# A change to a kernel

A Trainium2 kernel in Tile. Each change is traced through the code before it is run; then its result is given, and at the end why.

## The inputs

From the reference program:

~~~python
kernel_name = 'mk_perceiver_d2_seqx_r4_3895b4'
~~~

The reference program's inputs, by name, type and shape:

~~~text
x: float32 [64, 32, 256]
ctx_1024: float32 [64, 257, 256]
mask_SxS2_ik1: int32 [32, 257]
L0_xattn_Wq: float32 [256, 256]
L0_xattn_bq: float32 [256]
L0_xattn_Wk: float32 [256, 256]
L0_xattn_bk: float32 [256]
L0_xattn_Wv: float32 [256, 256]
L0_xattn_bv: float32 [256]
L0_attn_ln1_g: float32 [256]
L0_attn_ln1_b: float32 [256]
L0_attn_ln2_g: float32 [256]
L0_attn_ln2_b: float32 [256]
L0_attn_time_decay: float32 [256]
L0_attn_time_first: float32 [256]
L0_attn_tm_k: float32 [1, 1, 256]
L0_attn_tm_v: float32 [1, 1, 256]
L0_attn_tm_r: float32 [1, 1, 256]
L0_attn_Wk: float32 [256, 256]
L0_attn_Wv: float32 [256, 256]
L0_attn_Wr: float32 [256, 256]
L0_attn_Wo: float32 [256, 256]
L0_attn_cm_k: float32 [1, 1, 256]
L0_attn_cm_r: float32 [1, 1, 256]
L0_attn_Wck: float32 [1024, 256]
L0_attn_Wcr: float32 [256, 256]
L0_attn_Wcv: float32 [256, 1024]
L0_ffn_Wg: float32 [256, 8]
L0_ffn_We: float32 [8, 256, 256]
L0_ffn_be: float32 [8, 256]
L1_xattn_wq: float32 [256, 256]
L1_xattn_wk: float32 [128, 256]
L1_xattn_wv: float32 [128, 256]
L1_xattn_wo: float32 [256, 256]
L1_xattn_ln_gamma: float32 [256]
L1_xattn_ln_beta: float32 [256]
L1_attn_in_proj_w: float32 [1024, 256]
L1_attn_in_proj_b: float32 [1024]
L1_attn_conv_w: float32 [512, 1, 4]
L1_attn_conv_b: float32 [512]
L1_attn_x_proj_w: float32 [33, 512]
L1_attn_x_proj_b: float32 [33]
L1_attn_A_log: float32 [512, 16]
L1_attn_D: float32 [512]
L1_attn_out_proj_w: float32 [256, 512]
L1_attn_out_proj_b: float32 [256]
L1_attn_ln_gamma: float32 [256]
L1_attn_ln_beta: float32 [256]
L1_ffn_gate_w: float32 [8, 256]
L1_ffn_gate_b: float32 [8]
L1_ffn_rms_w: float32 [8]
L1_ffn_w1: float32 [8, 256, 512]
L1_ffn_b1: float32 [8, 512]
L1_ffn_w2: float32 [8, 512, 256]
L1_ffn_b2: float32 [8, 256]
~~~

## The kernel

This version passes the check below. Parts that the changes do not touch are left out, as marked.

~~~python
from contextlib import ExitStack
import concourse.bass as bass
import concourse.tile as tile
from concourse import mybir
from concourse.masks import make_identity
from concourse._compat import with_exitstack
F32 = mybir.dt.float32
BF16 = mybir.dt.bfloat16
I32 = mybir.dt.int32
AF = mybir.ActivationFunctionType
ALU = mybir.AluOpType
AX = mybir.AxisListType
P = 128
NB, T, S, D = 64, 32, 257, 256
NTOK = NB * T
NT = NTOK // P
NBLK = 4
BT = NTOK // NBLK
NEG = -1.0e9
BIG = -1.0e38
MAGIC = 12582912.0
LN_EPS = 1e-5
RMS_EPS = 1e-6
F32_EPS = 1.1920928955078125e-07
_CHAN = [
# ... lines 26 to 34 left out
CHAN_AT, _n = {}, 0
for _name, _k in _CHAN:
    CHAN_AT[_name] = _n
    _n += _k
NCHAN = _n
class Ctx:
    pass
def _consts(k):
    nc, c = k.nc, k.const
    k.ident = c.tile([P, P], F32, name="ident", tag="ident")
    make_identity(nc, k.ident)
    k.identb = c.tile([P, P], BF16, name="identb", tag="identb")
    nc.vector.tensor_copy(k.identb, k.ident)
    k.ones = c.tile([P, P], F32, name="ones", tag="ones")
    nc.gpsimd.memset(k.ones, 1.0)
    k.eps = {}
    for j, e in enumerate((LN_EPS, RMS_EPS, F32_EPS)):
        k.eps[e] = c.tile([P, 1], F32, name=f"eps{j}", tag=f"eps{j}")
        nc.gpsimd.memset(k.eps[e], e)
    k.bmask = c.tile([P, 4], F32, name="bmask", tag="bmask")
    nc.vector.tensor_reduce(k.bmask, k.ident.rearrange("p (j n) -> p j n", n=32), AX.X, ALU.add)
    k.chan = c.tile([P, NCHAN], F32, name="chan", tag="chan")
    nc.scalar.dma_start(k.chan, k.i["chan"])
def _chan(k, name, j=0):
    at = CHAN_AT[name] + j
    return k.chan[:, at : at + 1]
def _rsqrt(k, out, in_, scale, eps):
    n = in_.shape[0]
    k.nc.scalar.activation(out, in_, AF.Sqrt, bias=k.eps[eps][:n], scale=scale)
    k.nc.vector.reciprocal(out, out)
def _stats(k, tiles, tag):
    nc = k.nc
    mv = k.small.tile([P, 4, 2], F32, name="mv", tag=f"mv{tag}")
    for j, t in enumerate(tiles):
        st = k.small.tile([P, 6], F32, name="st", tag="st")
        nc.vector.bn_stats(st, t)
        nc.vector.bn_aggr(mv[:, j, :], st)
    rstd = k.small.tile([P, 4], F32, name="rstd", tag=f"rstd{tag}")
    _rsqrt(k, rstd, mv[:, :, 1], 1.0, LN_EPS)
    return mv, rstd
def _norm(k, out, x, mv, rstd, j):
    k.nc.vector.tensor_scalar(out, x, mv[:, j, 0:1], rstd[:, j : j + 1], ALU.subtract, ALU.mult)
def _to_channels(k, tiles, evac):
    for c in range(2):
        ps = k.psa.tile([P, BT], F32, name="tps", tag="a")
        for j, t in enumerate(tiles):
            k.nc.tensor.transpose(ps[:, j * P : (j + 1) * P], t[:, c * P : (c + 1) * P], k.ident)
        evac(c, ps)
def _load_w(k, pool, name, nk, n, eng=None):
    t = pool.tile([P, nk, n], F32, name=f"w_{name}", tag=f"w_{name}")
    (eng or k.nc.sync).dma_start(t, k.i[name].rearrange("(k p) n -> p k n", p=P))
    return t
def stage0(k):
    nc, i = k.nc, k.i
    with ExitStack() as es:
        w = es.enter_context(k.tc.tile_pool(name="w0", bufs=1))
        blk = es.enter_context(k.tc.tile_pool(name="blk0", bufs=2))
        ld = es.enter_context(k.tc.tile_pool(name="ld0", bufs=2))
        wk = es.enter_context(k.tc.tile_pool(name="wk0", bufs=2))
# ... lines 94 to 96 left out
        bv = w.tile([1, D], F32, name="bv", tag="bv")
        nc.scalar.dma_start(bv, i["L0_xattn_bv"])
        mask = w.tile([P, S], I32, name="mask", tag="mask")
        for j in range(4):
            nc.scalar.dma_start(mask[32 * j : 32 * j + 32, :], i["mask_SxS2_ik1"])
        off = w.tile([P, S], I32, name="off", tag="off")
        nc.vector.tensor_scalar(off, mask, 0.0, None, ALU.is_equal)
        neg = w.tile([P, S], F32, name="neg", tag="neg")
        nc.gpsimd.memset(neg, NEG)
        for b in range(NBLK):
# ... lines 107 to 109 left out
            for j in range(4):
                t = wk.tile([P, D], F32, name="xn", tag="xn", bufs=4)
                _norm(k, t, xs[j], mv, rstd, j)
                xn.append(t)
            xnT = blk.tile([P, 2, BT], F32, name="xnT", tag="xnT", bufs=1)
            _to_channels(k, xn, lambda c, ps: nc.scalar.copy(xnT[:, c, :], ps))
            qT = blk.tile([P, 2, BT], F32, name="qT", tag="qT", bufs=1)
            for o in range(2):
                ps = k.psa.tile([P, BT], F32, name="qps", tag="a")
# ... lines 119 to 121 left out
            qk = blk.tile([P, 2, BT], F32, name="qk", tag="qk")
            for d in range(2):
                ps = k.psa.tile([P, BT], F32, name="qkps", tag="a")
# ... lines 125 to 127 left out
            qb = k.small.tile([P, 4], F32, name="qb", tag="qb")
            ps = k.psb.tile([P, 4], F32, name="qbps", tag="b")
# ... lines 130 to 136 left out
            for j in range(4):
                g = 4 * b + j
                cT = ld.tile([P, 4, 2, S], F32, name="cT", tag="cT")
                nc.sync.dma_start(cT, i["ctxT"][g])
                cn = ld.tile([P, 4, 2, D], F32, name="cn", tag="cn")
                for e in range(4):
                    nc.sync.dma_start(cn[:, e], i["ctx"][4 * g + e, 0 : 2 * P, :].rearrange("(m p) d -> p m d", p=P))
                cl = ld.tile([4, D], F32, name="cl", tag="cl")
                nc.sync.dma_start(cl, i["ctx"][4 * g : 4 * g + 4, 2 * P, :])
                _quant_ctx(k, cn.rearrange("p e m d -> p (e m) d"), 8, P, k.cq[:, 8 * g : 8 * g + 8, :], k.cdq[:, 8 * g : 8 * g + 8], wk)
                sc = k.psa.tile([P, S], F32, name="sc", tag="a")
                for e in range(4):
                    r = slice(32 * e, 32 * e + 32)
                    for c in range(2):
                        nc.tensor.matmul(
# ... lines 152 to 154 left out
                s = wk.tile([P, S], F32, name="s", tag="s")
                nc.vector.tensor_scalar(s, sc, qb[:, j : j + 1], None, ALU.add)
                nc.vector.copy_predicated(s, off, neg)
                nm = k.small.tile([P, 1], F32, name="nm", tag="nm")
                nc.vector.tensor_reduce(nm, s, AX.X, ALU.max, negate=True)
                sm = k.small.tile([P, 1], F32, name="sm", tag="sm")
                p = wk.tile([P, S], F32, name="p", tag="p")
                nc.scalar.activation(p, s, AF.Exp, bias=nm, accum_out=sm)
                rs = k.small.tile([P, 1], F32, name="rs", tag="rs")
                nc.vector.reciprocal(rs, sm)
                pl = k.small.tile([P, 4], F32, name="pl", tag="pl")
                nc.vector.tensor_scalar(pl, k.bmask, p[:, 2 * P : 2 * P + 1], None, ALU.mult)
                pt_ps = k.psb.tile([P, 3, P], F32, name="pt_ps", tag="b")
                for m in range(2):
                    nc.tensor.transpose(pt_ps[:, m, :], p[:, m * P : (m + 1) * P], k.ident)
                nc.tensor.transpose(pt_ps[0:4, 2, :], pl, k.ident)
                pt = wk.tile([P, 3, P], F32, name="pt", tag="pt")
                nc.scalar.copy(pt[:, 0:2, :], pt_ps[:, 0:2, :])
                nc.scalar.copy(pt[0:4, 2, :], pt_ps[0:4, 2, :])
                av_ps = k.psb.tile([P, D], F32, name="av_ps", tag="b")
                nc.tensor.matmul(av_ps, pt[0:4, 2, :], cl, start=True, stop=False, skip_group_check=True)
                for m in range(2):
                    for e in range(4):
                        r = slice(32 * e, 32 * e + 32)
                        nc.tensor.matmul(av_ps[r, :], pt[:, m, r], cn[:, e, m, :], start=False, stop=m == 1, skip_group_check=True)
                av = wk.tile([P, D], F32, name="av", tag="av")
                nc.scalar.activation(av, av_ps, AF.Copy, scale=rs)
                avT_ps = k.psb.tile([P, 2, P], F32, name="avT_ps", tag="b")
                for c in range(2):
                    nc.tensor.transpose(avT_ps[:, c, :], av[:, c * P : (c + 1) * P], k.ident)
                avT = wk.tile([P, 2, P], F32, name="avT", tag="avT")
                nc.scalar.copy(avT, avT_ps)
                o_ps = k.psb.tile([P, D], F32, name="o_ps", tag="b")
                for c in range(2):
# ... lines 189 to 191 left out
def _quant_ctx(k, src, nt, n, ints, dq, pool):
    nc = k.nc
    ss = k.small.tile([P, 8], F32, name="ss", tag="q_ss")
    for t in range(nt):
        junk = pool.tile([P, D], F32, name="junk", tag="junk", bufs=1)
        nc.scalar.activation(junk[:n], src[:, t, :], AF.Square, accum_out=ss[:n, t : t + 1])
    rr = k.small.tile([P, 8], F32, name="rr", tag="q_rr")
    _rsqrt(k, rr[:n, :nt], ss[:n, :nt], 1.0 / D, RMS_EPS)
    _quant_tail(k, src, nt, n, rr, ints, dq, pool)
def _quant_tail(k, src, nt, n, rr, ints, dq, pool):
    nc = k.nc
    am = k.small.tile([P, 8], F32, name="am", tag="q_am")
    nc.vector.tensor_reduce(am[:n, :nt], src, AX.X, ALU.max, apply_absolute_value=True)
    nc.vector.tensor_tensor(am[:n, :nt], am[:n, :nt], rr[:n, :nt], ALU.mult)
    nc.vector.tensor_scalar(am[:n, :nt], am[:n, :nt], 1e-5, None, ALU.max)
    nc.vector.tensor_scalar(dq, am[:n, :nt], 1.0 / 127.0, None, ALU.mult)
    sc = k.small.tile([P, 8], F32, name="qsc", tag="q_sc")
    nc.vector.reciprocal(sc[:n, :nt], am[:n, :nt])
    nc.vector.tensor_scalar(sc[:n, :nt], sc[:n, :nt], 127.0, None, ALU.mult)
    nc.vector.tensor_tensor(sc[:n, :nt], sc[:n, :nt], rr[:n, :nt], ALU.mult)
    r = pool.tile([P, nt, D], F32, name="r", tag="q_r", bufs=1)
    for t in range(nt):
        nc.vector.tensor_scalar(r[:n, t, :], src[:, t, :], sc[:n, t : t + 1], MAGIC, ALU.mult, ALU.add)
    nc.vector.tensor_scalar(ints, r[:n], MAGIC, 127.0, ALU.subtract, ALU.min)
def _shift_mix(k, pool, hT, names):
    nc = k.nc
    d = pool.tile([P, 2, 16, T], F32, name="d", tag="u")
    nc.vector.tensor_tensor(
        d.rearrange("p c b t -> p (c b) t"),
        hT[:, :, :, 1:].rearrange("p c b t -> p (c b) t"),
        hT[:, :, :, 0:T].rearrange("p c b t -> p (c b) t"),
        ALU.subtract,
    )
    outs = []
    for n in names:
        o = pool.tile([P, 2, 16, T], F32, name="mix", tag="u")
        for c in range(2):
            nc.vector.scalar_tensor_tensor(o[:, c], d[:, c], _chan(k, n, c), hT[:, c, :, 0:T], ALU.mult, ALU.add)
        outs.append(o.rearrange("p c b t -> p c (b t)"))
    return outs
def stage1(k):
    nc, i = k.nc, k.i
    with ExitStack() as es:
        w = es.enter_context(k.tc.tile_pool(name="w1", bufs=1))
        u = es.enter_context(k.tc.tile_pool(name="u1", bufs=9))
        wk = es.enter_context(k.tc.tile_pool(name="wk1", bufs=1))
        wT = {n: _load_w(k, w, f"L0_attn_W{n}T", 2, D) for n in ("k", "v", "r", "o", "cr")}
        wck = _load_w(k, w, "L0_attn_WckT", 2, 4 * D)
        wcv = _load_w(k, w, "L0_attn_WcvT", 8, D)
        wdec = w.tile([P, 2], F32, name="wdec", tag="wdec")
        at = CHAN_AT["L0_attn_time_decay"]
        nc.scalar.activation(wdec, k.chan[:, at : at + 2], AF.Exp)
        nc.vector.tensor_scalar(wdec, wdec, -1.0, None, ALU.mult)
        wt = w.tile([P, 2, 16, T + 1], F32, name="wt", tag="wt")
        nc.gpsimd.memset(wt, BIG)
        for c in range(2):
            nc.vector.tensor_copy(wt[:, c, :, 1:], wdec[:, c : c + 1].unsqueeze(2).to_broadcast([P, 16, T]))
        def padded(name, fill):
            t = w.tile([P, 2, 16, T + 1], F32, name=name, tag=name)
            nc.gpsimd.memset(t, fill)
            return t
        hT, kp = padded("hT", 0.0), padded("kp", BIG)
        e1b, e2b, e2bv, vp = (padded(n, 0.0) for n in ("e1b", "e2b", "e2bv", "vp"))
        def seq(t):
            return t.rearrange("p c b t -> p (c b t)")
        def cur(t):
            return t[:, :, :, 1:].rearrange("p c b t -> p (c b) t")
        def prev(t):
            return t[:, :, :, 0:T].rearrange("p c b t -> p (c b) t")
        def flat(t):
            return t.rearrange("p c b t -> p (c b) t")
        def new(name="u"):
            return u.tile([P, 2, 16, T], F32, name=name, tag="u")
        def new_p(name):
            return u.tile([P, 2, 16, T + 1], F32, name=name, tag="u")
        def project(wname, xT, evac):
            for o in range(2):
                ps = k.psa.tile([P, BT], F32, name="prj", tag="a")
                for c in range(2):
                    nc.tensor.matmul(ps, wT[wname][:, c, o * P : (o + 1) * P], xT[:, c, :], start=c == 0, stop=c == 1)
                evac(o, ps)
        def norm_to(xs, scales, g, b):
            def evac(c, ps):
                nc.scalar.activation(
                    hT[:, c, :, 1:], ps.rearrange("p (b t) -> p b t", t=T), AF.Identity,
                    bias=_chan(k, b, c), scale=_chan(k, g, c),
                )
            hn = []
            for j in range(4):
                t = wk.tile([P, D], F32, name="hn", tag="hn", bufs=4)
                nc.vector.tensor_scalar(t, xs[j], scales[0][:, j, 0:1], scales[1][:, j : j + 1], ALU.subtract, ALU.mult)
                hn.append(t)
            _to_channels(k, hn, evac)
        for b in range(NBLK):
            xs = k.x[4 * b : 4 * b + 4]
            mv, rstd = _stats(k, xs, "1")
            xn = []
            for j in range(4):
                t = wk.tile([P, D], F32, name="xn", tag="xn", bufs=6)
                _norm(k, t, xs[j], mv, rstd, j)
                xn.append(t)
            r2 = k.small.tile([P, 4], F32, name="r2", tag="r2")
            nc.vector.tensor_tensor(r2, rstd, rstd, ALU.mult)
            nc.vector.tensor_tensor(r2, r2, mv[:, :, 1], ALU.mult)
            _rsqrt(k, r2, r2, 1.0, LN_EPS)
            nc.vector.tensor_tensor(r2, r2, rstd, ALU.mult)
            norm_to(xs, (mv, r2), "L0_attn_ln1_g", "L0_attn_ln1_b")
            xk, xv, xr = _shift_mix(k, u, hT, ["L0_attn_tm_k", "L0_attn_tm_v", "L0_attn_tm_r"])
            def seqs(ps):
                return ps.rearrange("p (b t) -> p b t", t=T)
            project("k", xk, lambda o, ps: nc.scalar.copy(kp[:, o, :, 1:], seqs(ps)))
            project("v", xv, lambda o, ps: nc.scalar.copy(vp[:, o, :, 1:], seqs(ps)))
            sr = new("sr")
            project("r", xr, lambda o, ps: nc.scalar.activation(sr[:, o], seqs(ps), AF.Sigmoid))
            pp = new_p("pp")
            nc.vector.tensor_tensor_scan(seq(pp), seq(wt), seq(kp), BIG, ALU.add, ALU.max)
            t1 = new("t1")
            nc.vector.tensor_tensor(flat(t1), prev(pp), cur(wt), ALU.add)
            nc.vector.tensor_tensor(flat(t1), flat(t1), cur(pp), ALU.subtract)
            nc.scalar.activation(cur(e1b), flat(t1), AF.Exp)
            t2 = new("t2")
            nc.gpsimd.tensor_tensor(flat(t2), cur(kp), cur(pp), ALU.subtract)
            nc.scalar.activation(cur(e2b), flat(t2), AF.Exp)
            nc.gpsimd.tensor_tensor(cur(e2bv), cur(e2b), cur(vp), ALU.mult)
            aa, bb = new_p("aa"), new_p("bb")
            nc.vector.tensor_tensor_scan(seq(aa), seq(e1b), seq(e2bv), 0.0, ALU.mult, ALU.add)
            nc.vector.tensor_tensor_scan(seq(bb), seq(e1b), seq(e2b), 0.0, ALU.mult, ALU.add)
            p, e1, e2 = new("p"), new("e1"), new("e2")
            for c in range(2):
                uc = _chan(k, "L0_attn_time_first", c)
                nc.vector.scalar_tensor_tensor(p[:, c], kp[:, c, :, 1:], uc, pp[:, c, :, 0:T], ALU.add, ALU.max)
                nc.vector.scalar_tensor_tensor(e2[:, c], kp[:, c, :, 1:], uc, p[:, c], ALU.add, ALU.subtract)
            nc.gpsimd.tensor_tensor(flat(e1), prev(pp), flat(p), ALU.subtract)
            nc.scalar.activation(e2, e2, AF.Exp)
            nc.scalar.activation(e1, e1, AF.Exp)
            num, den = new("num"), new("den")
            nc.vector.tensor_tensor(flat(den), flat(e1), prev(bb), ALU.mult)
            nc.vector.tensor_tensor(flat(den), flat(den), flat(e2), ALU.add)
            nc.vector.reciprocal(flat(den), flat(den))
            nc.gpsimd.tensor_tensor(flat(e2), flat(e2), cur(vp), ALU.mult)
            nc.vector.tensor_tensor(flat(num), flat(e1), prev(aa), ALU.mult)
            nc.vector.tensor_tensor(flat(num), flat(num), flat(e2), ALU.add)
            nc.gpsimd.tensor_tensor(flat(sr), flat(sr), flat(den), ALU.mult)
            nc.vector.tensor_tensor(flat(num), flat(num), flat(sr), ALU.mult)
            rw = num.rearrange("p c b t -> p c (b t)")
            for j in range(4):
                ps = k.psb.tile([P, D], F32, name="wo", tag="b")
                for c in range(2):
                    nc.tensor.matmul(ps, rw[:, c, j * P : (j + 1) * P], wT["o"][:, c, :], start=c == 0, stop=c == 1)
                nc.vector.tensor_tensor(xn[j], ps, xn[j], ALU.add)
                nc.gpsimd.tensor_tensor(xs[j], xs[j], xn[j], ALU.add)
            mv2, rstd2 = _stats(k, xn, "1b")
            norm_to(xn, (mv2, rstd2), "L0_attn_ln2_g", "L0_attn_ln2_b")
            xk, xr = _shift_mix(k, u, hT, ["L0_attn_cm_k", "L0_attn_cm_r"])
            kk = wk.tile([P, 8, BT], F32, name="kk", tag="kk")
            for h in range(8):
                ps = k.psa.tile([P, BT], F32, name="ck", tag="a")
                for c in range(2):
                    nc.tensor.matmul(ps, wck[:, c, h * P : (h + 1) * P], xk[:, c, :], start=c == 0, stop=c == 1)
                nc.scalar.activation(kk[:, h, :], ps, AF.Relu)
                nc.gpsimd.tensor_tensor(kk[:, h, :], kk[:, h, :], kk[:, h, :], ALU.mult)
            for j in range(4):
                r = slice(j * P, (j + 1) * P)
                ps = k.psb.tile([P, D], F32, name="cr", tag="b")
                for c in range(2):
                    nc.tensor.matmul(ps, xr[:, c, r], wT["cr"][:, c, :], start=c == 0, stop=c == 1)
                sg = wk.tile([P, D], F32, name="sg", tag="sg", bufs=2)
                nc.scalar.activation(sg, ps, AF.Sigmoid)
                ps2 = k.psb.tile([P, D], F32, name="cv", tag="b")
                for h in range(8):
                    nc.tensor.matmul(ps2, kk[:, h, r], wcv[:, h, :], start=h == 0, stop=h == 7)
                nc.vector.tensor_tensor(sg, ps2, sg, ALU.mult)
                nc.gpsimd.tensor_tensor(xs[j], xs[j], sg, ALU.add)
def stage2(k):
    nc, i = k.nc, k.i
    E = 8
    with ExitStack() as es:
        w = es.enter_context(k.tc.tile_pool(name="w2", bufs=1))
        wk = es.enter_context(k.tc.tile_pool(name="wk2", bufs=2))
        wg = _load_w(k, w, "L0_ffn_Wg", 2, E)
        we = w.tile([P, 2, E, D], F32, name="we", tag="we")
        for c in range(2):
            nc.sync.dma_start(we[:, c], i["L0_ffn_We"][:, c * P : (c + 1) * P, :].rearrange("e p d -> p e d"))
        be = w.tile([E, D], F32, name="be", tag="be")
        nc.scalar.dma_start(be, i["L0_ffn_be"])
        before = w.tile([P, E, E], F32, name="before", tag="before")
        nc.gpsimd.memset(before, 0.0)
        for e in range(1, E):
            nc.gpsimd.memset(before[:, e, 0:e], 1.0)
        for b in range(NBLK):
            xs = k.x[4 * b : 4 * b + 4]
            mv, rstd = _stats(k, xs, "2")
            xn = []
            for j in range(4):
                t = wk.tile([P, D], F32, name="xn", tag="xn", bufs=8)
                _norm(k, t, xs[j], mv, rstd, j)
                xn.append(t)
            xT = wk.tile([P, 2, BT], F32, name="xT", tag="xT")
            _to_channels(k, xn, lambda c, ps: nc.scalar.copy(xT[:, c, :], ps))
            lg = k.psb.tile([P, 4, E], F32, name="lg", tag="b")
            for j in range(4):
                for c in range(2):
                    nc.tensor.matmul(lg[:, j, :], xT[:, c, j * P : (j + 1) * P], wg[:, c, :], start=c == 0, stop=c == 1)
            def rows(name):
                return k.small.tile([P, 4], F32, name=name, tag=name)
            def over(t):
                return t.unsqueeze(2).to_broadcast([P, 4, E])
            mx, sm = rows("mx"), rows("sm")
            pr = wk.tile([P, 4, E], F32, name="pr", tag="pr")
            nc.vector.tensor_reduce(mx, lg, AX.X, ALU.max)
            nc.vector.tensor_tensor(pr, lg, over(mx), ALU.subtract)
            nc.scalar.activation(pr, pr, AF.Exp)
            nc.vector.tensor_reduce(sm, pr, AX.X, ALU.add)
            nc.vector.reciprocal(sm, sm)
            nc.vector.tensor_tensor(pr, pr, over(sm), ALU.mult)
            mine = pr.unsqueeze(3).to_broadcast([P, 4, E, E])
            other = pr.unsqueeze(2).to_broadcast([P, 4, E, E])
            gt = wk.tile([P, 4, E, E], F32, name="gt", tag="gt")
            eq = wk.tile([P, 4, E, E], F32, name="eq", tag="eq")
            nc.vector.tensor_tensor(gt, other, mine, ALU.is_gt)
            nc.vector.tensor_tensor(eq, other, mine, ALU.is_equal)
            nc.vector.tensor_tensor(eq, eq, before.unsqueeze(1).to_broadcast([P, 4, E, E]), ALU.mult)
            nc.vector.tensor_tensor(gt, gt, eq, ALU.add)
            rank = wk.tile([P, 4, E], F32, name="rank", tag="rank")
            nc.vector.tensor_reduce(rank, gt, AX.X, ALU.add)
            nc.vector.tensor_scalar(rank, rank, 2.0, None, ALU.is_lt)
            nc.vector.tensor_tensor(pr, pr, rank, ALU.mult)
            nc.vector.tensor_reduce(sm, pr, AX.X, ALU.add)
            nc.vector.reciprocal(sm, sm)
            nc.vector.tensor_tensor(pr, pr, over(sm), ALU.mult)
            gT_ps = k.psb.tile([P, BT], F32, name="gT_ps", tag="b")
            for j in range(4):
                nc.tensor.transpose(gT_ps[0:E, j * P : (j + 1) * P], pr[:, j, :], k.ident)
            gT = wk.tile([E, BT], F32, name="gT", tag="gT")
            nc.scalar.copy(gT, gT_ps[0:E, :])
            for j in range(4):
                r = slice(j * P, (j + 1) * P)
                ps = k.psb.tile([P, D], F32, name="beps", tag="b")
                nc.tensor.matmul(ps, gT[:, r], be, start=True, stop=True)
                nc.vector.tensor_tensor(xs[j], ps, xs[j], ALU.add)
                for e in range(0, E, 2):
                    ps = k.psa.tile([P, 2, D], F32, name="weps", tag="a")
                    for c in range(2):
                        nc.tensor.matmul(ps, xT[:, c, r], we[:, c, e : e + 2, :], start=c == 0, stop=c == 1)
                    for f in range(2):
                        nc.vector.scalar_tensor_tensor(
                            xs[j], ps[:, f, :], pr[:, j, e + f : e + f + 1], xs[j], ALU.mult, ALU.add
                        )
def _weights_quant(k, w, wk):
# ... lines 441 to 443 left out
    for n in ("L1_xattn_wqT", "L1_xattn_wkvT", "L1_xattn_woT"):
        raw[n] = wk.tile([P, 2, D], F32, name=f"raw_{n}", tag="raw", bufs=3)
        nc.sync.dma_start(raw[n], i[n].rearrange("(k p) n -> p k n", p=P))
    sums = wk.tile([P, 4], F32, name="wsums", tag="wsums")
    for j, (_, n, lo, hi) in enumerate(parts):
        nc.vector.tensor_reduce(sums[:, j : j + 1], raw[n][:, :, lo:hi], AX.XY, ALU.add, apply_absolute_value=True)
    tot = k.psb.tile([P, 4], F32, name="wtot", tag="b")
    nc.tensor.matmul(tot, k.ones, sums, start=True, stop=True)
    mw = w.tile([P, 4], F32, name="mw", tag="mw")
    for j, (_, n, lo, hi) in enumerate(parts):
        nc.vector.tensor_scalar(mw[:, j : j + 1], tot[:, j : j + 1], 1.0 / ((hi - lo) * D), 1e-5, ALU.mult, ALU.max)
    sc = wk.tile([P, 4], F32, name="wsc", tag="wsc")
    nc.vector.reciprocal(sc, mw)
    wb = {n: w.tile([P, 2, D], BF16, name=f"b_{n}", tag=f"b_{n}") for n in raw}
    for j, (_, n, lo, hi) in enumerate(parts):
        r = wk.tile([P, 2, D], F32, name="wr", tag="wr")[:, :, 0 : hi - lo]
# ... lines 460 to 463 left out
def stage3(k):
    nc, i = k.nc, k.i
    with ExitStack() as es:
        w = es.enter_context(k.tc.tile_pool(name="w3", bufs=1))
        wk = es.enter_context(k.tc.tile_pool(name="wk3", bufs=2))
        wq, wkv, wo, mw = _weights_quant(k, w, wk)
        gamma = w.tile([P, D], F32, name="gamma", tag="gamma")
        beta = w.tile([P, D], F32, name="beta", tag="beta")
        nc.scalar.dma_start(gamma, i["L1_xattn_ln_gamma"].partition_broadcast(P))
        nc.scalar.dma_start(beta, i["L1_xattn_ln_beta"].partition_broadcast(P))
        half = w.tile([P, 2], F32, name="half", tag="half")
        nc.vector.tensor_reduce(half, k.ident.rearrange("p (i l d) -> p l i d", l=2, d=16), AX.XY, ALU.add)
        diag = w.tile([4, 4, 32], F32, name="diag", tag="diag")
        nc.vector.tensor_copy(diag, k.ident[0:4, 0:4].unsqueeze(2).to_broadcast([4, 4, 32]))
        pick = w.tile([NB, NB, 4], F32, name="pick", tag="pick")
        nc.vector.tensor_copy(pick, k.ident[0:NB, 0:NB].unsqueeze(2).to_broadcast([NB, NB, 4]))
        qsc = w.tile([P, 1], F32, name="qsc", tag="qsc")
        nc.vector.tensor_tensor(qsc, mw[:, 0:1], mw[:, 1:2], ALU.mult)
        nc.vector.tensor_scalar(qsc, qsc, 0.25, None, ALU.mult)
        last = w.tile([NB, 1, D], F32, name="last", tag="last")
        nc.sync.dma_start(last[:, 0, :], i["ctx"][:, 2 * P, :])
        lq = w.tile([NB, 1, D], BF16, name="lq", tag="lq")
        ldq = w.tile([NB, 1], F32, name="ldq", tag="ldq")
        _quant_ctx(k, last, 1, NB, lq, ldq, wk)
        lqT_ps = k.psb.tile([P, 2, NB], BF16, name="lqT_ps", tag="b")
        for c in range(2):
            nc.tensor.transpose(lqT_ps[:, c, :], lq[:, 0, c * P : (c + 1) * P], k.identb[0:NB, 0:NB])
        lqT = w.tile([P, 2, NB], BF16, name="lqT", tag="lqT")
        nc.scalar.copy(lqT, lqT_ps)
        lkv_ps = k.psb.tile([NB, D], F32, name="lkv_ps", tag="b")
        for c in range(2):
            nc.tensor.matmul(lkv_ps, lqT[:, c, :], wkv[:, c, :], start=c == 0, stop=c == 1)
        lkv = w.tile([NB, D], F32, name="lkv", tag="lkv")
        nc.vector.tensor_scalar(lkv, lkv_ps, ldq, None, ALU.mult)
        lkT_ps = k.psb.tile([P, NB], F32, name="lkT_ps", tag="b")
        nc.tensor.transpose(lkT_ps, lkv[:, 0:P], k.ident[0:NB, 0:NB])
        lkT = w.tile([P, NB], F32, name="lkT", tag="lkT")
        nc.scalar.copy(lkT, lkT_ps)
        for b in range(NBLK):
            xs = k.x[4 * b : 4 * b + 4]
            mv, rstd = _stats(k, xs, "3")
            xn = wk.tile([P, 4, D], F32, name="xn", tag="xn")
            for j in range(4):
                _norm(k, xn[:, j, :], xs[j], mv, rstd, j)
            rr = k.small.tile([P, 8], F32, name="rr", tag="q_rr")
# ... lines 509 to 511 left out
            xq = wk.tile([P, 4, D], BF16, name="xq", tag="xq")
            dq = k.small.tile([P, 4], F32, name="dq", tag="dq")
            _quant_tail(k, xn, 4, P, rr, xq, dq, wk)
            nc.vector.tensor_scalar(dq, dq, qsc, None, ALU.mult)
            o4 = wk.tile([P, 4, 4, 2, 2, 16], F32, name="o4", tag="o4")
            for j in range(4):
                g = 4 * b + j
                xqT_ps = k.psb.tile([P, 2, P], BF16, name="xqT_ps", tag="b")
                for c in range(2):
                    nc.tensor.transpose(xqT_ps[:, c, :], xq[:, j, c * P : (c + 1) * P], k.identb)
                xqT = wk.tile([P, 2, P], BF16, name="xqT", tag="xqT")
                nc.scalar.copy(xqT, xqT_ps)
                q_ps = k.psb.tile([P, D], F32, name="q_ps", tag="b")
                for c in range(2):
                    nc.tensor.matmul(q_ps, xqT[:, c, :], wq[:, c, :], start=c == 0, stop=c == 1)
                q = wk.tile([P, D], F32, name="q", tag="q")
                nc.vector.tensor_scalar(q, q_ps, dq[:, j : j + 1], None, ALU.mult)
                qT_ps = k.psb.tile([P, 2, 4, T], F32, name="qT_ps", tag="b")
                for h in range(2):
                    nc.tensor.transpose(qT_ps[:, h].rearrange("p e n -> p (e n)"), q[:, h * P : (h + 1) * P], k.ident)
                qm = wk.tile([P, 4, 2, 2, T], F32, name="qm", tag="qm")
# ... lines 533 to 536 left out
                kT = wk.tile([P, 4, S], F32, name="kT", tag="kT")
                kv = wk.tile([P, 4, 2, D], F32, name="kv", tag="kv")
                for e in range(4):
                    cqT_ps = k.psb.tile([P, 2, 2, P], BF16, name="cqT_ps", tag="b")
# ... lines 541 to 543 left out
                    cqT = wk.tile([P, 2, 2, P], BF16, name="cqT", tag="cqT")
                    nc.scalar.copy(cqT, cqT_ps)
                    for m in range(2):
                        kv_ps = k.psb.tile([P, D], F32, name="kv_ps", tag="b")
# ... lines 548 to 551 left out
                    kT_ps = k.psb.tile([P, 2, P], F32, name="kT_ps", tag="b")
# ... lines 553 to 556 left out
                vl_ps = k.psb.tile([4, 4, P], F32, name="vl_ps", tag="b")
                for e in range(4):
                    nc.tensor.matmul(vl_ps[:, e, :], pick[:, 4 * g + e, :], lkv[:, P : 2 * P], start=True, stop=True)
                vl = wk.tile([4, 4, P], F32, name="vl", tag="vl")
# ... lines 561 to 563 left out
                for e in range(4):
                    p = wk.tile([P, 4, S], F32, name="p", tag="p")
                    nm = k.small.tile([P, 4], F32, name="nm", tag="nm3")
                    sm = k.small.tile([P, 4], F32, name="sm", tag="sm3")
                    for h in range(4):
                        r = slice(32 * h, 32 * h + 32)
                        sc = k.psa.tile([P, S], F32, name="sc", tag="a")
# ... lines 571 to 573 left out
                    rs = k.small.tile([P, 4], F32, name="rs", tag="rs3")
                    nc.vector.reciprocal(rs, sm)
                    nc.vector.tensor_scalar(rs, rs, mw[:, 2:3], None, ALU.mult)
                    pt = wk.tile([P, 2, 4, P], F32, name="pt", tag="pt")
                    for m in range(2):
                        pt_ps = k.psa.tile([P, 4, P], F32, name="pt_ps", tag="a")
# ... lines 580 to 582 left out
                    pl_ps = k.psb.tile([4, P], F32, name="pl_ps", tag="b")
                    nc.tensor.transpose(pl_ps, p[:, :, 2 * P], k.ident)
                    pl = wk.tile([4, P], F32, name="pl", tag="pl")
                    nc.scalar.copy(pl, pl_ps)
                    o_ps = k.psb.tile([P, 4, 2, 16], F32, name="o_ps", tag="b")
# ... lines 588 to 605 left out
            y = wk.tile([P, 4, D], F32, name="y", tag="xn")
# ... lines 607 to 610 left out
            yq = wk.tile([P, 4, D], BF16, name="yq", tag="xq")
            dy = k.small.tile([P, 4], F32, name="dy", tag="dq")
            _quant_ctx(k, y, 4, P, yq, dy, wk)
            nc.vector.tensor_scalar(dy, dy, mw[:, 3:4], None, ALU.mult)
            for j in range(4):
                yqT_ps = k.psb.tile([P, 2, P], BF16, name="yqT_ps", tag="b")
                for c in range(2):
                    nc.tensor.transpose(yqT_ps[:, c, :], yq[:, j, c * P : (c + 1) * P], k.identb)
                yqT = wk.tile([P, 2, P], BF16, name="yqT", tag="xqT")
                nc.scalar.copy(yqT, yqT_ps)
                ps = k.psb.tile([P, D], F32, name="wo_ps", tag="b")
# ... lines 622 to 624 left out
def stage4(k):
    nc, i = k.nc, k.i
    N, C = 16, 4
    with ExitStack() as es:
        w = es.enter_context(k.tc.tile_pool(name="w4", bufs=1))
        wk = es.enter_context(k.tc.tile_pool(name="wk4", bufs=2))
        dram = es.enter_context(k.tc.tile_pool(name="dram4", bufs=2, space=bass.MemoryType.DRAM))
# ... lines 632 to 634 left out
        bx = w.tile([2 * N + 1, 1], F32, name="bx", tag="bx")
        nc.scalar.dma_start(bx, i["L1_attn_x_proj_b"])
        bout = w.tile([1, D], F32, name="bout", tag="bout")
        nc.scalar.dma_start(bout, i["L1_attn_out_proj_b"])
        gamma = w.tile([P, D], F32, name="gamma", tag="gamma")
        beta = w.tile([P, D], F32, name="beta", tag="beta")
        nc.scalar.dma_start(gamma, i["L1_attn_ln_gamma"].partition_broadcast(P))
        nc.scalar.dma_start(beta, i["L1_attn_ln_beta"].partition_broadcast(P))
        A = w.tile([P, C, N], F32, name="A", tag="A")
# ... lines 644 to 647 left out
        for n in range(2):
            t = w.tile([P, C, 16, T], F32, name=f"dA{n}", tag=f"dA{n}")
            nc.gpsimd.memset(t[:, :, :, 0:1], 0.0)
            dA.append(t)
        xpad = w.tile([P, C, 16, T + 3], F32, name="xpad", tag="xpad")
        nc.gpsimd.memset(xpad[:, :, :, 0:3], 0.0)
        for b in range(NBLK):
# ... lines 655 to 657 left out
            for j in range(4):
                t = wk.tile([P, D], F32, name="xn", tag="xn", bufs=6)
                _norm(k, t, xs[j], mv, rstd, j)
                xn.append(t)
            xT = wk.tile([P, 2, BT], F32, name="xT", tag="xT", bufs=1)
            _to_channels(k, xn, lambda c, ps: nc.scalar.copy(xT[:, c, :], ps))
            zs = wk.tile([P, C, BT], F32, name="zs", tag="zs", bufs=1)
            for o in range(8):
                ps = k.psa.tile([P, BT], F32, name="inps", tag="a")
# ... lines 667 to 675 left out
            xc = wk.tile([P, C, 16, T], F32, name="xc", tag="xc")
# ... lines 677 to 686 left out
            ssm_ps = k.psb.tile([2 * N + 1, BT], F32, name="ssm_ps", tag="b")
            for c in range(C):
                nc.tensor.matmul(ssm_ps, wx[:, c, :], xcf[:, c, :], start=c == 0, stop=c == C - 1)
            ssm = wk.tile([2 * N + 1, BT], F32, name="ssm", tag="ssm", bufs=1)
            nc.scalar.activation(ssm, ssm_ps, AF.Identity, bias=bx)
            dt = ssm[2 * N : 2 * N + 1, :]
            sp = wk.tile([2 * N + 1, 4, BT], F32, name="sp", tag="sp", bufs=1)
# ... lines 694 to 703 left out
            rows = dram.tile([2 * N + 1, BT], F32, name="rows", tag="rows")
            nc.scalar.dma_start(rows, ssm)
            dtb = wk.tile([P, BT], F32, name="dtb", tag="dtb")
            nc.sync.dma_start(dtb, rows[2 * N, :].partition_broadcast(P))
            dtx = wk.tile([P, C, BT], F32, name="dtx", tag="dtx", bufs=1)
            nc.vector.tensor_tensor(dtx, xcf, dtb.unsqueeze(1).to_broadcast([P, C, BT]), ALU.mult)
            y = wk.tile([P, C, BT], F32, name="y", tag="y")
# ... lines 711 to 714 left out
            for n in range(N):
                bc = wk.tile([P, 2, BT], F32, name="bc", tag="bc", bufs=3)
# ... lines 717 to 720 left out
                h = wk.tile([P, C, BT], F32, name="h", tag="h", bufs=3)
# ... lines 722 to 728 left out
            for j in range(4):
                ps = k.psb.tile([P, D], F32, name="outps", tag="b")
# ... lines 731 to 740 left out
def stage5(k, out):
    nc, i = k.nc, k.i
    E, H = 8, 32
    with ExitStack() as es:
        w = es.enter_context(k.tc.tile_pool(name="w5", bufs=1))
        wk = es.enter_context(k.tc.tile_pool(name="wk5", bufs=2))
        wg = _load_w(k, w, "L1_ffn_gate_wT", 2, E)
        bg = w.tile([1, E], F32, name="bg", tag="bg")
        nc.scalar.dma_start(bg, i["L1_ffn_gate_b"])
        rms = w.tile([P, E], F32, name="rms", tag="rms")
        nc.scalar.dma_start(rms, i["L1_ffn_rms_w"].partition_broadcast(P))
        b2 = w.tile([E, D], F32, name="b2", tag="b2")
        nc.scalar.dma_start(b2, i["L1_ffn_b2"])
        w1 = w.tile([P, 2, H, P], F32, name="w1", tag="w1")
        w2 = w.tile([P, H, D], F32, name="w2", tag="w2")
# ... lines 756 to 761 left out
        for b in range(NBLK):
# ... lines 763 to 765 left out
            for j in range(4):
                t = wk.tile([P, D], F32, name="xn", tag="xn", bufs=4)
                _norm(k, t, xs[j], mv, rstd, j)
                xn.append(t)
            xT = wk.tile([P, 2, BT], F32, name="xT", tag="xT")
            _to_channels(k, xn, lambda c, ps: nc.scalar.copy(xT[:, c, :], ps))
            lg_ps = k.psa.tile([P, 4, E], F32, name="lg_ps", tag="a")
# ... lines 773 to 776 left out
            def rows(name):
                return k.small.tile([P, 4], F32, name=name, tag=name)
            def over(t):
                return t.unsqueeze(2).to_broadcast([P, 4, E])
            lg = wk.tile([P, 4, E], F32, name="lg", tag="lg")
            sq = wk.tile([P, 4, E], F32, name="sq", tag="sq")
# ... lines 783 to 798 left out
            for j in range(4):
                ps = k.psb.tile([P, D], F32, name="acc", tag="b")
                nc.tensor.matmul(ps, k.ones[0:E, :], b2, start=True, stop=False)
                acc.append(ps)
            def up(h):
                ps = k.psa.tile([P, BT], F32, name="up", tag="a")
                for c in range(2):
                    nc.tensor.matmul(ps, w1[:, c, h, :], xT[:, c, :], start=c == 0, stop=c == 1)
                t = wk.tile([P, BT], F32, name="hid", tag="hid", bufs=4)
                nc.scalar.activation(t, ps, AF.Gelu, bias=_chan(k, "L1_ffn_b1", h))
                return t
            def down(h, t):
                for j in range(4):
                    nc.tensor.matmul(acc[j], t[:, j * P : (j + 1) * P], w2[:, h, :], start=False, stop=h == H - 1)
# ... lines 813 to 817 left out
            for j in range(4):
                o = wk.tile([P, D], F32, name="o", tag="o", bufs=4)
# ... lines 820 to 822 left out
def perceiver_kernel(ctx: ExitStack, tc: tile.TileContext, i: dict, out: bass.AP):
# ... lines 824 to 826 left out
    k.const = ctx.enter_context(tc.tile_pool(name="const", bufs=1))
    k.small = ctx.enter_context(tc.tile_pool(name="small", bufs=3))
    k.psa = ctx.enter_context(tc.tile_pool(name="psa", bufs=4, space=bass.MemoryType.PSUM))
    k.psb = ctx.enter_context(tc.tile_pool(name="psb", bufs=4, space=bass.MemoryType.PSUM))
    xpool = ctx.enter_context(tc.tile_pool(name="x", bufs=1))
    k.x = []
    for t in range(NT):
        xt = xpool.tile([P, D], F32, name=f"x{t}", tag=f"x{t}")
# ... lines 835 to 837 left out
    with tc.tile_pool(name="cq", bufs=1) as cqp:
        k.cq = cqp.tile([P, 8 * NT, D], BF16, name="cq", tag="cq")
        k.cdq = cqp.tile([P, 8 * NT], F32, name="cdq", tag="cdq")
# ... lines 841 to 882 left out
def kernel(**inputs):
# ... lines 884 to 887 left out
    for name, a in _layouts(inputs).items():
        arrays[f"in_{name}_dram"] = a
        args[name] = nc.dram_tensor(f"in_{name}_dram", a.shape, mybir.dt.from_np(a.dtype), kind="ExternalInput").ap()
    out = nc.dram_tensor("out_0_dram", (NTOK, D), F32, kind="ExternalOutput").ap()
# ... lines 892 to 896 left out
~~~

## The check

Each version is built for the chip and then run in the instruction-level simulator with its race detector on. The run must end, and the outputs must be finite and agree with the reference within bounds. A version can fail by a data race, a semaphore race, a deadlock, NaN or inf, wrong values, a read of memory that it has not written, or a refusal by the build. The simulator fills memory that was never written with NaN and refuses most reads of bytes that still belong to an earlier tile. Tile gives a tile its slot at its first write; tiles of one tag take their slots in the order in which the code first writes them, while other ready work may be reordered; a deadlock over slots is found when the kernel is built.

## Change 1, to the kernel above

~~~diff
--- before.py
+++ after.py
@@ -215,7 +215,7 @@
     nc.vector.tensor_scalar(ints, r[:n], MAGIC, 127.0, ALU.subtract, ALU.min)
 def _shift_mix(k, pool, hT, names):
     nc = k.nc
-    d = pool.tile([P, 2, 16, T], F32, name="d", tag="u")
+    d = pool.tile([P, 2, 16, T], F32, name="d", tag="mix", bufs=4)
     nc.vector.tensor_tensor(
         d.rearrange("p c b t -> p (c b) t"),
         hT[:, :, :, 1:].rearrange("p c b t -> p (c b) t"),
@@ -224,7 +224,7 @@
     )
     outs = []
     for n in names:
-        o = pool.tile([P, 2, 16, T], F32, name="mix", tag="u")
+        o = pool.tile([P, 2, 16, T], F32, name="mix", tag="mix", bufs=4)
         for c in range(2):
             nc.vector.scalar_tensor_tensor(o[:, c], d[:, c], _chan(k, n, c), hT[:, c, :, 0:T], ALU.mult, ALU.add)
         outs.append(o.rearrange("p c b t -> p c (b t)"))
@@ -233,7 +233,7 @@
     nc, i = k.nc, k.i
     with ExitStack() as es:
         w = es.enter_context(k.tc.tile_pool(name="w1", bufs=1))
-        u = es.enter_context(k.tc.tile_pool(name="u1", bufs=9))
+        u = es.enter_context(k.tc.tile_pool(name="u1", bufs=12))
         wk = es.enter_context(k.tc.tile_pool(name="wk1", bufs=1))
         wT = {n: _load_w(k, w, f"L0_attn_W{n}T", 2, D) for n in ("k", "v", "r", "o", "cr")}
         wck = _load_w(k, w, "L0_attn_WckT", 2, 4 * D)
@@ -242,35 +242,37 @@
         at = CHAN_AT["L0_attn_time_decay"]
         nc.scalar.activation(wdec, k.chan[:, at : at + 2], AF.Exp)
         nc.vector.tensor_scalar(wdec, wdec, -1.0, None, ALU.mult)
-        wt = w.tile([P, 2, 16, T + 1], F32, name="wt", tag="wt")
-        nc.gpsimd.memset(wt, BIG)
-        for c in range(2):
-            nc.vector.tensor_copy(wt[:, c, :, 1:], wdec[:, c : c + 1].unsqueeze(2).to_broadcast([P, 16, T]))
-        def padded(name, fill):
-            t = w.tile([P, 2, 16, T + 1], F32, name=name, tag=name)
+        at = CHAN_AT["L0_attn_time_first"]
+        uw = w.tile([P, 2], F32, name="uw", tag="uw")
+        nc.vector.tensor_tensor(uw, wdec, k.chan[:, at : at + 2], ALU.add)
+        def padded(name, fill, shape=(16, T + 1)):
+            t = w.tile([P, *shape], F32, name=name, tag=name)
             nc.gpsimd.memset(t, fill)
             return t
-        hT, kp = padded("hT", 0.0), padded("kp", BIG)
-        e1b, e2b, e2bv, vp = (padded(n, 0.0) for n in ("e1b", "e2b", "e2bv", "vp"))
+        wt, kp, e1b, e2b, e2bv = [], [], [], [], []
+        for c in range(2):
+            wt.append(padded(f"wt{c}", BIG))
+            nc.vector.tensor_copy(wt[c][:, :, 1:], wdec[:, c : c + 1].unsqueeze(2).to_broadcast([P, 16, T]))
+            kp.append(padded(f"kp{c}", BIG))
+            e1b.append(padded(f"e1b{c}", 0.0))
+            e2b.append(padded(f"e2b{c}", 0.0))
+            e2bv.append(padded(f"e2bv{c}", 0.0))
+        hTs = [padded(f"hT{n}", 0.0, (2, 16, T + 1)) for n in range(2)]
         def seq(t):
-            return t.rearrange("p c b t -> p (c b t)")
-        def cur(t):
-            return t[:, :, :, 1:].rearrange("p c b t -> p (c b) t")
-        def prev(t):
-            return t[:, :, :, 0:T].rearrange("p c b t -> p (c b) t")
-        def flat(t):
-            return t.rearrange("p c b t -> p (c b) t")
-        def new(name="u"):
-            return u.tile([P, 2, 16, T], F32, name=name, tag="u")
+            return t.rearrange("p b t -> p (b t)")
+        def new(name):
+            return u.tile([P, 16, T], F32, name=name, tag="u")
         def new_p(name):
-            return u.tile([P, 2, 16, T + 1], F32, name=name, tag="u")
-        def project(wname, xT, evac):
-            for o in range(2):
-                ps = k.psa.tile([P, BT], F32, name="prj", tag="a")
-                for c in range(2):
-                    nc.tensor.matmul(ps, wT[wname][:, c, o * P : (o + 1) * P], xT[:, c, :], start=c == 0, stop=c == 1)
-                evac(o, ps)
-        def norm_to(xs, scales, g, b):
+            return u.tile([P, 16, T + 1], F32, name=name, tag="u")
+        def project(wname, xT, o):
+            ps = k.psa.tile([P, 16, T], F32, name="prj", tag="a")
+            for c in range(2):
+                nc.tensor.matmul(
+                    ps.rearrange("p b t -> p (b t)"), wT[wname][:, c, o * P : (o + 1) * P], xT[:, c, :],
+                    start=c == 0, stop=c == 1,
+                )
+            return ps
+        def norm_to(hT, xs, scales, g, b):
             def evac(c, ps):
                 nc.scalar.activation(
                     hT[:, c, :, 1:], ps.rearrange("p (b t) -> p b t", t=T), AF.Identity,
@@ -288,52 +290,50 @@
             xn = []
             for j in range(4):
                 t = wk.tile([P, D], F32, name="xn", tag="xn", bufs=6)
-                _norm(k, t, xs[j], mv, rstd, j)
+                nc.gpsimd.tensor_scalar(t, xs[j], mv[:, j, 0:1], rstd[:, j : j + 1], ALU.subtract, ALU.mult)
                 xn.append(t)
             r2 = k.small.tile([P, 4], F32, name="r2", tag="r2")
             nc.vector.tensor_tensor(r2, rstd, rstd, ALU.mult)
             nc.vector.tensor_tensor(r2, r2, mv[:, :, 1], ALU.mult)
             _rsqrt(k, r2, r2, 1.0, LN_EPS)
             nc.vector.tensor_tensor(r2, r2, rstd, ALU.mult)
-            norm_to(xs, (mv, r2), "L0_attn_ln1_g", "L0_attn_ln1_b")
-            xk, xv, xr = _shift_mix(k, u, hT, ["L0_attn_tm_k", "L0_attn_tm_v", "L0_attn_tm_r"])
-            def seqs(ps):
-                return ps.rearrange("p (b t) -> p b t", t=T)
-            project("k", xk, lambda o, ps: nc.scalar.copy(kp[:, o, :, 1:], seqs(ps)))
-            project("v", xv, lambda o, ps: nc.scalar.copy(vp[:, o, :, 1:], seqs(ps)))
-            sr = new("sr")
-            project("r", xr, lambda o, ps: nc.scalar.activation(sr[:, o], seqs(ps), AF.Sigmoid))
-            pp = new_p("pp")
-            nc.vector.tensor_tensor_scan(seq(pp), seq(wt), seq(kp), BIG, ALU.add, ALU.max)
-            t1 = new("t1")
-            nc.vector.tensor_tensor(flat(t1), prev(pp), cur(wt), ALU.add)
-            nc.vector.tensor_tensor(flat(t1), flat(t1), cur(pp), ALU.subtract)
-            nc.scalar.activation(cur(e1b), flat(t1), AF.Exp)
-            t2 = new("t2")
-            nc.gpsimd.tensor_tensor(flat(t2), cur(kp), cur(pp), ALU.subtract)
-            nc.scalar.activation(cur(e2b), flat(t2), AF.Exp)
-            nc.gpsimd.tensor_tensor(cur(e2bv), cur(e2b), cur(vp), ALU.mult)
-            aa, bb = new_p("aa"), new_p("bb")
-            nc.vector.tensor_tensor_scan(seq(aa), seq(e1b), seq(e2bv), 0.0, ALU.mult, ALU.add)
-            nc.vector.tensor_tensor_scan(seq(bb), seq(e1b), seq(e2b), 0.0, ALU.mult, ALU.add)
-            p, e1, e2 = new("p"), new("e1"), new("e2")
+            hT = hTs[0]
+            norm_to(hT, xs, (mv, r2), "L0_attn_ln1_g", "L0_attn_ln1_b")
+            xk, xv, xr = _shift_mix(k, wk, hT, ["L0_attn_tm_k", "L0_attn_tm_v", "L0_attn_tm_r"])
+            rw = wk.tile([P, 2, BT], F32, name="rw", tag="rw", bufs=1)
             for c in range(2):
                 uc = _chan(k, "L0_attn_time_first", c)
-                nc.vector.scalar_tensor_tensor(p[:, c], kp[:, c, :, 1:], uc, pp[:, c, :, 0:T], ALU.add, ALU.max)
-                nc.vector.scalar_tensor_tensor(e2[:, c], kp[:, c, :, 1:], uc, p[:, c], ALU.add, ALU.subtract)
-            nc.gpsimd.tensor_tensor(flat(e1), prev(pp), flat(p), ALU.subtract)
-            nc.scalar.activation(e2, e2, AF.Exp)
-            nc.scalar.activation(e1, e1, AF.Exp)
-            num, den = new("num"), new("den")
-            nc.vector.tensor_tensor(flat(den), flat(e1), prev(bb), ALU.mult)
-            nc.vector.tensor_tensor(flat(den), flat(den), flat(e2), ALU.add)
-            nc.vector.reciprocal(flat(den), flat(den))
-            nc.gpsimd.tensor_tensor(flat(e2), flat(e2), cur(vp), ALU.mult)
-            nc.vector.tensor_tensor(flat(num), flat(e1), prev(aa), ALU.mult)
-            nc.vector.tensor_tensor(flat(num), flat(num), flat(e2), ALU.add)
-            nc.gpsimd.tensor_tensor(flat(sr), flat(sr), flat(den), ALU.mult)
-            nc.vector.tensor_tensor(flat(num), flat(num), flat(sr), ALU.mult)
-            rw = num.rearrange("p c b t -> p c (b t)")
+                kc, e1bc, e2bc, e2bvc = kp[c], e1b[c], e2b[c], e2bv[c]
+                nc.scalar.copy(kc[:, :, 1:], project("k", xk, c))
+                v = new("v")
+                nc.scalar.copy(v, project("v", xv, c))
+                sr = new("sr")
+                nc.scalar.activation(sr, project("r", xr, c), AF.Sigmoid)
+                pp = new_p("pp")
+                nc.vector.tensor_tensor_scan(seq(pp), seq(wt[c]), seq(kc), BIG, ALU.add, ALU.max)
+                q = new("q")
+                nc.vector.scalar_tensor_tensor(q, kc[:, :, 1:], uc, pp[:, :, 0:T], ALU.add, ALU.subtract)
+                e1, e2 = new("e1"), new("e2")
+                for t, op, sign in ((e1bc, ALU.max, -1.0), (e2bc, ALU.min, 1.0)):
+                    nc.vector.tensor_scalar(t[:, :, 1:], q, uw[:, c : c + 1], 0.0, ALU.subtract, op)
+                    nc.scalar.activation(t[:, :, 1:], t[:, :, 1:], AF.Exp, scale=sign)
+                nc.gpsimd.tensor_tensor(e2bvc[:, :, 1:], e2bc[:, :, 1:], v, ALU.mult)
+                nc.vector.tensor_scalar(e1, q, 0.0, None, ALU.max)
+                nc.vector.tensor_scalar(e2, q, 0.0, None, ALU.min)
+                nc.scalar.activation(e1, e1, AF.Exp, scale=-1.0)
+                nc.scalar.activation(e2, e2, AF.Exp)
+                aa, bb = new_p("aa"), new_p("bb")
+                nc.vector.tensor_tensor_scan(seq(bb), seq(e1bc), seq(e2bc), 0.0, ALU.mult, ALU.add)
+                nc.vector.tensor_tensor_scan(seq(aa), seq(e1bc), seq(e2bvc), 0.0, ALU.mult, ALU.add)
+                num, den = new("num"), new("den")
+                nc.vector.tensor_tensor(den, e1, bb[:, :, 0:T], ALU.mult)
+                nc.vector.tensor_tensor(den, den, e2, ALU.add)
+                nc.vector.reciprocal(den, den)
+                nc.gpsimd.tensor_tensor(e2, e2, v, ALU.mult)
+                nc.vector.tensor_tensor(num, e1, aa[:, :, 0:T], ALU.mult)
+                nc.vector.tensor_tensor(num, num, e2, ALU.add)
+                nc.gpsimd.tensor_tensor(sr, sr, den, ALU.mult)
+                nc.vector.tensor_tensor(rw[:, c].rearrange("p (b t) -> p b t", t=T), num, sr, ALU.mult)
             for j in range(4):
                 ps = k.psb.tile([P, D], F32, name="wo", tag="b")
                 for c in range(2):
@@ -341,27 +341,36 @@
                 nc.vector.tensor_tensor(xn[j], ps, xn[j], ALU.add)
                 nc.gpsimd.tensor_tensor(xs[j], xs[j], xn[j], ALU.add)
             mv2, rstd2 = _stats(k, xn, "1b")
-            norm_to(xn, (mv2, rstd2), "L0_attn_ln2_g", "L0_attn_ln2_b")
-            xk, xr = _shift_mix(k, u, hT, ["L0_attn_cm_k", "L0_attn_cm_r"])
-            kk = wk.tile([P, 8, BT], F32, name="kk", tag="kk")
+            hT = hTs[1]
+            norm_to(hT, xn, (mv2, rstd2), "L0_attn_ln2_g", "L0_attn_ln2_b")
+            xk, xr = _shift_mix(k, wk, hT, ["L0_attn_cm_k", "L0_attn_cm_r"])
+            sgs, cvs = [], []
+            for j in range(4):
+                ps = k.psa.tile([P, D], F32, name="cr", tag="a")
+                for c in range(2):
+                    nc.tensor.matmul(ps, xr[:, c, j * P : (j + 1) * P], wT["cr"][:, c, :], start=c == 0, stop=c == 1)
+                sg = wk.tile([P, D], F32, name="sg", tag="sg", bufs=4)
+                nc.scalar.activation(sg, ps, AF.Sigmoid)
+                sgs.append(sg)
+                cvs.append(k.psb.tile([P, D], F32, name="cv", tag="b"))
+            def up(h):
+                ps = k.psa.tile([P, BT], F32, name="ck", tag="a")
+                for c in range(2):
+                    nc.tensor.matmul(ps, wck[:, c, h * P : (h + 1) * P], xk[:, c, :], start=c == 0, stop=c == 1)
+                kk = wk.tile([P, BT], F32, name="kk", tag="kk", bufs=3)
+                nc.scalar.activation(kk, ps, AF.Relu)
+                nc.gpsimd.tensor_tensor(kk, kk, kk, ALU.mult)
+                return kk
+            ahead = [up(0), up(1)]
             for h in range(8):
-                ps = k.psa.tile([P, BT], F32, name="ck", tag="a")
-                for c in range(2):
-                    nc.tensor.matmul(ps, wck[:, c, h * P : (h + 1) * P], xk[:, c, :], start=c == 0, stop=c == 1)
-                nc.scalar.activation(kk[:, h, :], ps, AF.Relu)
-                nc.gpsimd.tensor_tensor(kk[:, h, :], kk[:, h, :], kk[:, h, :], ALU.mult)
-            for j in range(4):
-                r = slice(j * P, (j + 1) * P)
-                ps = k.psb.tile([P, D], F32, name="cr", tag="b")
-                for c in range(2):
-                    nc.tensor.matmul(ps, xr[:, c, r], wT["cr"][:, c, :], start=c == 0, stop=c == 1)
-                sg = wk.tile([P, D], F32, name="sg", tag="sg", bufs=2)
-                nc.scalar.activation(sg, ps, AF.Sigmoid)
-                ps2 = k.psb.tile([P, D], F32, name="cv", tag="b")
-                for h in range(8):
-                    nc.tensor.matmul(ps2, kk[:, h, r], wcv[:, h, :], start=h == 0, stop=h == 7)
-                nc.vector.tensor_tensor(sg, ps2, sg, ALU.mult)
-                nc.gpsimd.tensor_tensor(xs[j], xs[j], sg, ALU.add)
+                if h + 2 < 8:
+                    ahead.append(up(h + 2))
+                kk = ahead.pop(0)
+                for j in range(4):
+                    nc.tensor.matmul(cvs[j], kk[:, j * P : (j + 1) * P], wcv[:, h, :], start=h == 0, stop=h == 7)
+            for j in range(4):
+                nc.vector.tensor_tensor(sgs[j], cvs[j], sgs[j], ALU.mult)
+                nc.gpsimd.tensor_tensor(xs[j], xs[j], sgs[j], ALU.add)
 def stage2(k):
     nc, i = k.nc, k.i
     E = 8
~~~

### Trace

1. The diff in order.
- `_shift_mix`: `d` and `o` move from tag "u" to tag "mix", `bufs=4`, and the callers pass pool `wk`.
- Pool `u1`: 9 to 12 slots, tiles now `[P,16,T]` or `[P,16,T+1]`.
- Constants: new `uw`; `wt`, `kp`, `e1b`, `e2b`, `e2bv` become lists of one tile per channel half; `hT` becomes `hTs[0]` and `hTs[1]`; `vp` is removed, as are `cur`, `prev` and `flat`.
- `project` returns its PSUM tile; `norm_to` takes `hT`.
- `xn` is made by `nc.gpsimd.tensor_scalar`.
- The WKV recurrence is rewritten per half `c` through `q`, and the result goes to `rw`.
- Channel mix: four `cr` tiles in "a", four `cv` tiles held in "b", `kk` of `[P,BT]` with 3 slots, `sg` with 4.

2. Mix slots. Block 0, first call: `d`, `xk`, `xv`, `xr` take 4 slots of 4. `d` is written first and last read by the third mix. Second call: `d`, `xk`, `xr`. Do these need a slot whose readers come later in the code? The last readers of the first `xk`, `xv`, `xr` are the `project` calls at c=1, which precede `xk, xr = _shift_mix(k, wk, hT, ["L0_attn_cm_k", ...])`. Block 1 wants four slots, and the last readers of block 0's second set are the `up(7)` and `cr` matmuls, also earlier. No cycle.

3. Slots of "u". One half first-writes `v, sr, pp, q, e1, e2, bb, aa, den, num`: 10 tiles. At c=1, `v` and `sr` take slots 11 and 12; `pp` needs a release from c=0. All readers of c=0's tiles end with the multiply into `rw[:, 0]`, which comes before c=1 in the code. None of the c=0 instructions needs a tile of c=1. Block 3, c=1 has the same shape. `aa` is named before `bb`, but slots go by first write and both have room, so the exchange is harmless.

4. Pad columns. `kc[:, :, 1:]` and the other writes leave column 0 alone. `padded` writes BIG into `wt{c}`, `kp{c}` and 0.0 into `e1b{c}`, `e2b{c}`, `e2bv{c}`. The scans read all 528 elements, every one covered by the memset or by the per-block write. `pp`, `aa` and `bb` are written whole by the scans before `[:, :, 0:T]` is read. Both `hTs` are zero-filled, so column 0 is the zero shift in each. `v` is written whole and read only at 32 columns per sequence. Nothing is read unwritten.

5. Is the algebra equal? The old code has pp_t = max(pp' + w, k), e1b = exp(pp' + w - pp_t), e2b = exp(k - pp_t), with pp' the previous value. With q = k + u - pp' and uw = w + u, q - uw = k - pp' - w. Then e1b = exp(-max(q-uw, 0)) and e2b = exp(min(q-uw, 0)), which is what the pairs `(e1bc, ALU.max, -1.0)` and `(e2bc, ALU.min, 1.0)` produce. For the output, e1 = exp(pp' - max(k+u, pp')) = exp(-max(q,0)) and e2 = exp(min(q,0)), matching the two lines after. `uw` is `wdec` plus time_first, taken after `wdec` was multiplied by -1, so its sign is right.

6. Large numbers. At a pad column the scan adds BIG to the state: the first gives -2e38, and max with -1e38 is -1e38; later ones give about -1e38. All lie inside fp32's 3.4e38. At t=0, q is about 1e38. `scale=-1.0` gives exp(-1e38) = 0, and min gives exp(0) = 1. So e1b=0, e2b=1, den = 0·0 + 1 = 1. For later t, one of e1 and e2 is 1 and bb is at least about 1, so `reciprocal(den)` stays finite. The extra rounding of k+u-pp'-uw is a few fp32 ulps of ordinary values, except at t=0, where the clamp absorbs it.

7. In-place use. `t[:, :, 1:]` is written by VectorE, then exponentiated in place by ScalarE; `e2bvc` is made from it by GpSimd with `v`. `e2` is multiplied by `v` only after `den` has read it in code order. Could the `e2 * v` write overtake the `den` add? The tile framework tracks that write-after-read and emits the wait. `sr*den` goes in place on GpSimd after the reciprocal, and `num*sr` follows on VectorE. No edge is hand-made.

8. Operands. `nc.gpsimd.tensor_scalar(t, xs[j], mv[...], rstd[...])` touches SBUF alone, so the GpSimd ban on PSUM in the Trainium skill's PSUM page is kept. Other new GpSimd operands (`e2bc`, `v`, `sr`, `den`, `kk`) are SBUF too. PSUM reads sit on ScalarE, and on VectorE once per instruction (`cvs[j]` with an SBUF `sgs[j]`). Both pointer scalars are fp32. VectorE's paired SBUF inputs all start at partition 0.

9. Projections. `ps` is `[P,16,T]` fp32 = 2048 bytes, one bank; its flat view has 512 columns against `xT[:, c, :]` of 512. `wT[wname][:, c, o*P:(o+1)*P]` is unchanged. The two matmuls carry start and stop correctly. The copy to `kc[:, :, 1:]` is 16×32 on both sides. In `rw[:, c].rearrange("p (b t) -> p b t", t=T)`, token order b·32+t is the same as the old flattening, so the `wo` matmuls slice the same tokens.

10. Channel mix PSUM. "b" has 4 slots. The `wo` tiles are evacuated before. `cvs` are first written in order j=0..3 at h=0 and stay open to h=7; no other "b" tile is first-written meanwhile. Each is in its own bank, so the Trainium skill's PSUM page warning about two open groups clearing each other in one bank does not apply. "a" carries 4 `cr` tiles, each drained by Sigmoid, then `ck` tiles drained by Relu.

11. `kk` slots. Before h=0: kk0, kk1. At h=0 `up(2)` takes the third, then kk0 is consumed. At h=1 `up(3)` needs kk0's slot, whose four matmuls are earlier in code. At h=5 `up(7)` takes kk4's. At h=6 and 7 no `up` runs, and pops give kk6, kk7. Each h pairs with `wcv[:, h, :]`. All eight are used once. `sg` needs 4 of 4 slots, read at the end of the block before the next block writes.

12. `xn` and `hn`. Four `xn` per block out of 6 slots; their last readers are `_stats` and the second `norm_to`, earlier than the next block's third. `hn` takes 4, drained by transposes. `xs[j]` is read by GpSimd for `xn` and updated later by GpSimd after the residual, tracked.

13. Space per partition. `u`: 9×4224 = 38016 to 12×2112 = 25344, down 12672. `w`: 7×4224 = 29568 to 10×2112 + 2×4224 = 29568, plus the small `uw`. `wk`: 28672 to 4096 + 6144 + 16384 + 4096 + 6144 + 4096 = 40960, up 12288. The net is slightly below the old sum.

14. Weighing. No fault has been found. The riskiest new accesses are the clamped exponents fed from q near 1e38, closed by the `ALU.max`/`ALU.min` against 0.0 with signs -1 and 1, and the four held `cv` banks, closed by every other new PSUM tile in that span being tag "a". A remaining doubt is the build's acceptance of `tensor_scalar` with two pointer scalars on GpSimd, on which the Trainium skill does not say; its operands break no stated rule. The forecast is a pass.

Verdict before the run: it passes the check (chance of passing: 91 in 100).

### Result

The version passed the check. It also gave the right result on a Trainium2 chip.

## Why change 1 passed

A near version deadlocked:

~~~text
DeadlockException: Deadlock detected!
Tile mix_2097 (needed by I-2098, InstTensorScalarPtr from kernel.py::229) is waiting for a slot of tag 'mix' (without tag= or offset=, a tile's tag is its name) of pool 'wk1' (bufs=1); all of that tag's slots are held by d_2095.
If the tiles on a line above must be live at the same time, raise bufs= for their tag or give some of them another tag.
  line 894, in kernel: with tile.TileContext(nc) as tc:
~~~

From that version to this one (the hunks that bear on the fault; 3 others are left out):

~~~diff
--- before.py
+++ after.py
@@ -216,5 +216,5 @@
 def _shift_mix(k, pool, hT, names):
     nc = k.nc
-    d = pool.tile([P, 2, 16, T], F32, name="d", tag="mix")
+    d = pool.tile([P, 2, 16, T], F32, name="d", tag="mix", bufs=4)
     nc.vector.tensor_tensor(
         d.rearrange("p c b t -> p (c b) t"),
@@ -225,5 +225,5 @@
     outs = []
     for n in names:
-        o = pool.tile([P, 2, 16, T], F32, name="mix", tag="mix")
+        o = pool.tile([P, 2, 16, T], F32, name="mix", tag="mix", bufs=4)
         for c in range(2):
             nc.vector.scalar_tensor_tensor(o[:, c], d[:, c], _chan(k, n, c), hT[:, c, :, 0:T], ALU.mult, ALU.add)
~~~

The place nearest to breaking is `_shift_mix`, now called with `wk`, whose pool `wk1` has a default of one slot per tag. The first mix writes `o` while it reads `d`, and the three outputs `xk, xv, xr` stay live until the `project` calls at c=1. So `d` and three mixes need four slots at once, which `tag="mix", bufs=4` on both tiles gives. The second call needs three. Its slots come free because the last readers of the first set stand earlier in the code.

The near version had the same tag without `bufs=4`. Its message names pool `wk1` with `bufs=1`, `d_2095` as the holder, and `mix_2097` as the waiter, needed by an `InstTensorScalarPtr`. That is the first mix waiting for the slot of the `d` it must itself read, so the slot can never be released. The rule comes from the message: tiles that must be live together need that many slots of their tag. The kernel before the change was protected by tag "u" in `u1`, with `bufs=9`. The build stopped there, so the near version's other differences were not run.

The trace in hindsight. The forecast was right. Step 2 decided it: it counts `d`, `xk`, `xv`, `xr` as "4 slots of 4" and finds every last reader earlier in the code. Recounted, step 3's ten "u" tiles per half, step 11's three `kk` slots and step 13's sums (12672 down, 12288 up) all hold. Step 14 left open whether the build takes `tensor_scalar` with two pointer scalars on GpSimd. The pass settles that for the build, and the chip run gave the right result with it. Step 7 rested on the framework's tracked dependencies, which the result does not contradict.

To carry over. When a helper's tiles move to another pool under a shared tag, take the tiles' own `bufs=`, or without one that pool's default slot count, and compare it with the number of tiles live at once, the tile that the helper makes and itself reads and all its returned outputs included.
